# A change to a kernel

A Trainium2 kernel in raw Bass. Each change is traced through the code before it is run; then its result is given, and at the end why.

## The inputs

From the reference program:

~~~python
kernel_name = 'mk_xattn_ffn_d1_seqx_r8_95a137'
~~~

The reference program's inputs, by name, type and shape:

~~~text
x: float32 [4, 256, 128]
ctx_1024: float32 [4, 64, 128]
L0_xattn_Wq: float32 [128, 1024]
L0_xattn_Wk: float32 [128, 1024]
L0_xattn_Wv: float32 [128, 1024]
L0_xattn_Wo: float32 [1024, 128]
L0_ffn_router_w: float32 [32, 128]
L0_ffn_expert_weights: float32 [32, 128, 128]
~~~

## The kernel

This version passes the check below. Parts that the changes do not touch are left out, as marked.

~~~python
from contextlib import ExitStack
import numpy as np
import concourse.bass as bass
from concourse import mybir
F32 = mybir.dt.float32
F32R = mybir.dt.float32r
U32 = mybir.dt.uint32
ALU = mybir.AluOpType
ACT = mybir.ActivationFunctionType
AX = mybir.AxisListType
P = 128
B, N, D = 4, 256, 128
M = 64
H, DH = 16, 64
E = 32
NT = B * N // P
TB = N // P
C = H * DH // P
BANK = 512
EB = BANK // D
EC = E // EB
EPS = 1e-5
WARM_UP = 8
SCALE = DH ** -0.5
DVE_CHUNKS = (1, 3, 5, 7)
ND, NA = len(DVE_CHUNKS), EC - len(DVE_CHUNKS)
DVE_MERGED = 3
SUMMED_BY_PE = 2
FB = 4
LAG = 3
FILLS = [(what, b, half) for what, b in (("K", 0), ("G", 0), ("V", 0), ("U", 0),
                                         ("K", 2), ("G", 1), ("V", 2), ("U", 1),
                                         ("G", 2), ("U", 2), ("G", 3), ("U", 3)) for half in range(2)]
assert len(FILLS) == LAG * EC and len(FILLS) % FB == 0
def dve_fills(n):
    return sum(what != "U" for what, _, _ in FILLS[:n])
def filled(what, b):
    return FILLS.index((what, b, 1)) + 1
def build(nc, x, xT, ctxT, wk, wqT, wv, wo, rwT, we, ident_d, sel_d, iota_d, out):
    with ExitStack() as ctx:
        def sb(name, shape, dt=F32):
            return ctx.enter_context(nc.sbuf_tensor(name, shape, dt))
        def sem(name):
            return ctx.enter_context(nc.semaphore(name))
        x_in = sb("x_in", [P, NT, D])
        ctx_t = sb("ctx_t", [P, B, M])
        wk_sb = sb("wk_sb", [P, H * DH])
        wq_sb = sb("wq_sb", [P, C, P])
        wv_sb = sb("wv_sb", [P, H * DH])
        wo_sb = sb("wo_sb", [P, C, D])
        rw_sb = sb("rw_sb", [P, E])
        we_sb = sb("we_sb", [P, E * D])
        we_hi = sb("we_hi", [P, E * D], F32R)
        we_lo = sb("we_lo", [P, E * D], F32R)
        ident = sb("ident", [P, P])
        sel_in = sb("sel_in", [2 * H, H * M])
        sel = sb("sel", [2 * H, H * M], F32R)
        iota = sb("iota", [P, E])
        warm = sb("warm", [P, 1])
        zeros = sb("zeros", [P, P])
        kt_bd = sb("kt_bd", [P, C, B, 2 * M])
        vt_bd = sb("vt_bd", [P, C, B, 2 * M])
        g_hi = sb("g_hi", [P, B, H * M], F32R)
        g_lo = sb("g_lo", [P, B, H * M], F32R)
        u_sb = sb("u_sb", [P, B, C, D])
        wq_sum = sb("wq_sum", [P, C])
        wq_mean = sb("wq_mean", [P, C])
        xin_hi = sb("xin_hi", [P, NT, P], F32R)
        xin_lo = sb("xin_lo", [P, NT, P], F32R)
        mhalf = sb("mhalf", [P, NT])
        st1 = sb("st1", [P, NT, 6])
        mv1 = sb("mv1", [P, NT, 2])
        ve1 = sb("ve1", [P, NT])
        rstd1 = sb("rstd1", [P, NT])
        nmax = sb("nmax", [P, 2, H])
        nmax_hl = sb("nmax_hl", [P, 2, 2 * H], F32R)
        nmaxT = sb("nmaxT", [2 * H, 2, P], F32R)
        prob = sb("prob", [P, 2, H, M])
# ... lines 79 to 100 left out
        acc = sb("acc", [P, 2, 2, D])
        abuf = [w[:, n * BANK:(n + 1) * BANK] for w in (wk_sb, wv_sb) for n in range(2)]
        pacc = sb("pacc", [P, 2, BANK])
        pfold = sb("pfold", [P, 2 * D])
        psum2 = sb("psum2", [P, 2, D])
        o_sb = x_in
        xin_t = x1
        sim = ctx.enter_context(nc.psum_tensor("sim", [P, 2 * BANK], F32))
        attn_ps, misc_ps, *slot_ps = [
            ctx.enter_context(nc.psum_tensor(n, [P, BANK], F32))
            for n in ("attn_ps", "misc_ps", *(f"slot{n}_ps" for n in range(FB)))]
        maxT_ps = misc_ps[0:2 * H, 0:P]
        xnT_ps = misc_ps[:, P:2 * P]
# ... lines 114 to 117 left out
        out_stored = sem("out_stored")
        zeroed = sem("zeroed")
        zeros_ready = sem("zeros_ready")
        sel_ready = sem("sel_ready")
        fill_ready = sem("fill_ready")
        fill_act = sem("fill_act")
        fill_dve = sem("fill_dve")
        stats1 = sem("stats1")
        ve1_ready = sem("ve1_ready")
        rstd1_ready = sem("rstd1_ready")
        wq_summed = sem("wq_summed")
        wq_mean_done = sem("wq_mean_done")
        wq_ready = [sem("wq0_ready"), sem("wq1_ready")]
        xin_hi_ready = sem("xin_hi_ready")
        xin_lo_ready = sem("xin_lo_ready")
# ... lines 133 to 172 left out
        banks_summed = sem("banks_summed")
        half_merged = sem("half_merged")
        acc_merged = sem("acc_merged")
        o_ready = sem("o_ready")
        block = ctx.enter_context(nc.Block())
        def in_dve(k):
            return k // EC * ND + sum(c < k % EC for c in DVE_CHUNKS)
        def banks_of_pool(j):
            return NA - SUMMED_BY_PE * (j == NT - 1)
        def in_act(k):
            return k - in_dve(k)
        def centre_wq(engine, wait_ge, n):
            w = slice(n * C // 2, (n + 1) * C // 2)
            wait_ge(wq_mean_done, n + 1)
            engine.tensor_tensor(wq_sb[:, w, :], wq_sb[:, w, :],
                                 wq_mean[:, w].unsqueeze(2).broadcast_to([P, C // 2, D]),
                                 ALU.subtract).then_inc(wq_ready[n], 1)
        def steps():
            for i in range(NT + LAG):
                yield (i, *(0 <= i - d < NT for d in (0, 1, 2, LAG)))
        @block.sync
        def _(sp):
            sp.dma_start(ctx_t[:, :, :], ctxT).then_inc(ld["ctx"], 16)
            for n in range(2):
                w = slice(n * C // 2, (n + 1) * C // 2)
                sp.dma_start(wq_sb[:, w, :], wqT[:, w, :]).then_inc(ld[f"wq{n}"], 16)
                if n == 0:
                    w = slice(H * DH // 2, H * DH)
                    sp.dma_start(wk_sb[:, w], wk[:, w]).then_inc(ld["wk1"], 16)
            sp.dma_start(xin_t[:, 0:4, :], xT[:, 0:4, :]).then_inc(ld["xT0"], 16)
            sp.dma_start(x_in[:, 0:4, :], x[:, 0:4, :]).then_inc(ld["x0"], 16)
            sp.dma_start(wv_sb[:, :], wv).then_inc(ld["wv"], 16)
            sp.dma_start(wo_sb[:, :, :], wo).then_inc(ld["wo"], 16)
            sp.dma_start(ident[:, :], ident_d).then_inc(ld["ident"], 16)
            sp.dma_start(sel_in[:, :], sel_d).then_inc(ld["sel"], 16)
            sp.dma_start(xin_t[:, 4:8, :], xT[:, 4:8, :]).then_inc(ld["xT1"], 16)
            sp.dma_start(x_in[:, 4:8, :], x[:, 4:8, :]).then_inc(ld["x1"], 16)
            sp.dma_start(iota[:, :], iota_d).then_inc(ld["iota"], 16)
            sp.dma_start(rw_sb[:, :], rwT).then_inc(ld["rw"], 16)
            for n in range(4):
                w = slice(n * E * D // 4, (n + 1) * E * D // 4)
                sp.dma_start(we_sb[:, w], we[:, w]).then_inc(ld[f"we{n}"], 16)
            for j in range(NT):
                sp.wait_ge(o_ready, j + 1)
                sp.dma_start(out[:, j, :], o_sb[:, j, :]).then_inc(out_stored, 16)
            sp.wait_ge(out_stored, 16 * NT)
        @block.tensor
        def _(pe):
            def fill(n):
                what, b, half = FILLS[n]
                ps = slot_ps[n % FB]
                if n >= FB:
                    pe.wait_ge(fill_act, n - FB + 1)
                    pe.wait_ge(fill_dve, dve_fills(n - FB + 1))
                if what == "K" and b == 0:
                    if half == 0:
                        pe.wait_ge(ld["ctx"], 16)
                    pe.wait_ge(ld[f"wk{half}"], 16)
                if what == "G":
                    n = FILLS.index(("K", b // 2 * 2, half)) + 1
                    pe.wait_ge(fill_act, n)
                    pe.wait_ge(fill_dve, dve_fills(n))
                if what == "G" and b == 0:
                    pe.wait_ge(wq_ready[half], 1)
                if what == "V" and b == 0 and half == 0:
                    pe.wait_ge(ld["wv"], 16)
                if what == "U":
                    n = FILLS.index(("V", b // 2 * 2, half)) + 1
                    pe.wait_ge(fill_act, n)
                    pe.wait_ge(fill_dve, dve_fills(n))
                if what == "U" and b == 0:
                    pe.wait_ge(ld["wo"], 16)
                for q in range(4):
                    c = 4 * half + q
                    if what in "KV":
                        w = wk_sb if what == "K" else wv_sb
                        lhs, rhs = w[:, c * P:(c + 1) * P], ctx_t[:, b:b + 2, :]
                    elif what == "G":
                        lhs, rhs = wq_sb[:, c, :], kt_bd[:, c, b, :]
                    else:
                        lhs, rhs = vt_bd[:, c, b, :], wo_sb[:, c, :]
                    mm = nc.tensor.matmul(ps[:, q * P:(q + 1) * P], lhs, rhs, start=True, stop=True)
                mm.then_inc(fill_ready, 1)
            def scores(i):
                b = i // TB
                if i:
                    pe.wait_ge(exp_done, i)
                if i % TB == 0:
                    pe.wait_ge(fill_dve, dve_fills(filled("G", b)))
                if i % 4 == 0:
                    pe.wait_ge(xin_lo_ready, i // 4 + 1)
                for s in range(2):
                    w = slice(s * BANK, (s + 1) * BANK)
                    nc.tensor.matmul(sim[:, w], xin_hi[:, i, :], g_hi[:, b, w], start=True, stop=False)
                    nc.tensor.matmul(sim[:, w], xin_hi[:, i, :], g_lo[:, b, w], start=False, stop=False)
                    mm = nc.tensor.matmul(sim[:, w], xin_lo[:, i, :], g_hi[:, b, w], start=False, stop=True)
                mm.then_inc(sim_ready, 1)
            def turn_max(i):
                pe.wait_ge(nmax_ready, i + 1)
                if i == 0:
                    pe.wait_ge(ld["ident"], 16)
                if i >= 2:
                    pe.wait_ge(logits_copied, i - 1)
                nc.tensor.transpose(maxT_ps, nmax_hl[:, i % 2, :].bitcast(F32), ident[:, :]).then_inc(nmaxT_ready, 1)
            def subtract_max(i):
                pe.wait_ge(nmaxT_copied, i + 1)
                if i == 0:
                    pe.wait_ge(sel_ready, 1)
                for s in range(2):
                    w = slice(s * BANK, (s + 1) * BANK)
                    mm = nc.tensor.matmul(sim[:, w], nmaxT[:, i % 2, :], sel[:, w], start=False, stop=True,
                                          skip_group_check=True)
                mm.then_inc(shifted, 1)
            def turn_attn(i, half):
                if half == 0:
                    pe.wait_ge(norm_done, i + 1)
                if 2 * i + half >= 1:
                    pe.wait_ge(attnT_copied, 2 * i + half)
                for q in range(4):
                    c = 4 * half + q
                    mm = nc.tensor.transpose(attn_ps[:, q * P:(q + 1) * P],
                                             prob[:, i % 2, 2 * c:2 * c + 2, :], ident[:, :])
                mm.then_inc(attnT_ready, 1)
            def attend(i):
                pe.wait_ge(attnT_copied, 2 * i + 2)
                if i:
                    pe.wait_ge(x1_done, i)
                if i % TB == 0:
                    pe.wait_ge(fill_act, filled("U", i // TB))
                for c in range(C):
                    mm = nc.tensor.matmul(av_ps, at[:, i % 2, c, :], u_sb[:, i // TB, c, :],
                                          start=(c == 0), stop=(c == C - 1))
                mm.then_inc(av_ready, 1)
            def turn_xn(i):
                pe.wait_ge(xn_ready, i + 1)
                if i + 1 < NT:
                    pe.wait_ge(nmaxT_copied, i + 2)
                if i:
                    pe.wait_ge(logits_copied, i)
                nc.tensor.transpose(xnT_ps, xn[:, i % 2, :], ident[:, :]).then_inc(xnT_ready, 1)
            def router(i):
                pe.wait_ge(xt_hi_ready, i + 1)
                if i == 0:
                    pe.wait_ge(ld["rw"], 16)
                nc.tensor.matmul(logits_ps, xt[:, i % 2, :], rw_sb[:, :], start=True, stop=True).then_inc(logits_ready, 1)
            def slot(i, c):
                if i < LAG:
                    return fill(EC * i + c)
                j = i - LAG
                if j >= NT:
                    return
                k = EC * j + c
                if c == 0:
                    pe.wait_ge(xt_split, j + 1)
                if k < EC and k % 2 == 0:
                    pe.wait_ge(we_lo_ready, k // 2 + 1)
                if k < FB:
                    n = len(FILLS) - FB + k + 1
                    pe.wait_ge(fill_act, n)
                    pe.wait_ge(fill_dve, dve_fills(n))
                elif (k - FB) % EC in DVE_CHUNKS:
                    pe.wait_ge(acc_step, EB * in_dve(k - FB + 1))
                else:
                    pe.wait_ge(act_weighed, in_act(k - FB + 1))
                o = slot_ps[k % FB][:, :]
                w = slice(c * BANK, (c + 1) * BANK)
                nc.tensor.matmul(o, xt_hi[:, j % 2, :], we_hi[:, w], start=True, stop=False)
                nc.tensor.matmul(o, xt_hi[:, j % 2, :], we_lo[:, w], start=False, stop=False)
                nc.tensor.matmul(o, xt_lo[:, j % 2, :], we_hi[:, w], start=False,
                                 stop=True).then_inc(ffn_ready, 1)
            def sum_banks():
                for n in range(NA * NT - SUMMED_BY_PE, NA * NT):
                    pe.wait_ge(act_weighed, n + 1)
                    for q in range(EB):
                        mm = nc.tensor.matmul(attn_ps[:, 0:D], ident[:, :], abuf[n % len(abuf)][:, q * D:(q + 1) * D],
                                              start=(n == NA * NT - SUMMED_BY_PE and q == 0),
                                              stop=(n == NA * NT - 1 and q == EB - 1))
                mm.then_inc(banks_summed, 1)
            for i, tile0, tile1, tile2, experts in steps():
                if i == 0:
                    pe.wait_ge(zeros_ready, 1)
                    for _ in range(WARM_UP):
                        nc.tensor.matmul(slot_ps[0][:, 0:P], zeros[:, :], zeros[:, :], start=True, stop=True)
                    slot(0, 0)
                    slot(0, 1)
# ... lines 358 to 427 left out
        def _(dve):
            def mean_wq(n):
                w = slice(n * C // 2, (n + 1) * C // 2)
                dve.wait_ge(ld[f"wq{n}"], 16)
                nc.vector.tensor_reduce(wq_sum[:, w], wq_sb[:, w, :], AX.X, ALU.add).then_inc(wq_summed, 1)
                dve.wait_ge(wq_summed, n + 1)
                nc.vector.tensor_scalar(wq_mean[:, w], wq_sum[:, w], 1.0 / D, None, ALU.mult).then_inc(wq_mean_done, 1)
            def variance_1(q):
                dve.wait_ge(ld[f"x{q}"], 16)
                for t in range(4 * q, 4 * q + 4):
                    nc.vector.bn_stats(st1[:, t, :], x_in[:, t, :]).then_inc(stats1, 1)
                for t in range(4 * q, 4 * q + 4):
                    dve.wait_ge(stats1, 4 * q + t + 1)
                    nc.vector.bn_aggr(mv1[:, t, :], st1[:, t, :]).then_inc(stats1, 1)
                dve.wait_ge(stats1, 8 * q + 8)
                nc.vector.tensor_scalar(ve1[:, 4 * q:4 * q + 4], mv1[:, 4 * q:4 * q + 4, 1], EPS, SCALE ** -2,
                                        ALU.add, ALU.mult).then_inc(ve1_ready, 1)
            def rest_x(q):
                dve.wait_ge(xin_hi_ready, q + 1)
                t = slice(4 * q, 4 * q + 4)
                nc.vector.tensor_tensor(xin_lo[:, t, :], xin_t[:, t, :], xin_hi[:, t, :].bitcast(F32),
                                        ALU.subtract).then_inc(xin_lo_ready, 1)
            def max_of(i):
                dve.wait_ge(sim_ready, i + 1)
                nc.vector.tensor_reduce(nmax[:, i % 2, :], sim[:, :].rearrange("p (h k) -> p h k", h=H),
                                        AX.X, ALU.max, negate=True).then_inc(nmax_done, 1)
            def max_hi(i):
                dve.wait_ge(nmax_done, i + 1)
                if i >= 2:
                    dve.wait_ge(nmaxT_ready, i - 1)
                nc.vector.tensor_copy(nmax_hl[:, i % 2, 0:H], nmax[:, i % 2, :]).then_inc(nmax_hi_done, 1)
            def max_lo(i):
                dve.wait_ge(nmax_hi_done, i + 1)
                nc.vector.tensor_tensor(nmax_hl[:, i % 2, H:2 * H], nmax[:, i % 2, :],
                                        nmax_hl[:, i % 2, 0:H].bitcast(F32), ALU.subtract).then_inc(nmax_ready, 1)
            def sum_of(i):
                dve.wait_ge(exp_done, i + 1)
                nc.vector.tensor_reduce(psum_h[:, i % 2, :], prob[:, i % 2, :, :], AX.X, ALU.add).then_inc(sum_done, 1)
            def sum_inverse(i):
                dve.wait_ge(sum_done, i + 1)
                if i >= 2:
                    dve.wait_ge(norm_done, i - 1)
                nc.vector.reciprocal(rsum_h[:, i % 2, :], psum_h[:, i % 2, :]).then_inc(rsum_ready, 1)
            def residual(i):
                dve.wait_ge(av_ready, i + 1)
                nc.vector.tensor_tensor(x1[:, i, :], av_ps, x_in[:, i, :], ALU.add).then_inc(x1_done, 1)
            def stats_2(i):
                dve.wait_ge(x1_done, i + 1)
                nc.vector.bn_stats(st2[:, i, :], x1[:, i, :]).then_inc(stats2, 1)
            def aggregate_2(i):
                dve.wait_ge(stats2, 2 * i + 1)
                nc.vector.bn_aggr(mv2[:, i, :], st2[:, i, :]).then_inc(stats2, 1)
            def variance_2(i):
                dve.wait_ge(stats2, 2 * i + 2)
                nc.vector.tensor_scalar(ve2[:, i:i + 1], mv2[:, i, 1:2], EPS, None, ALU.add).then_inc(ve2_ready, 1)
            def apply_norm_2(i):
                dve.wait_ge(rstd2_ready, i + 1)
                if i >= 2:
                    dve.wait_ge(xnT_ready, i - 1)
                nc.vector.tensor_scalar(xn[:, i % 2, :], x1[:, i, :], mv2[:, i, 0:1], rstd2[:, i:i + 1],
                                        ALU.subtract, ALU.mult).then_inc(xn_ready, 1)
            def rest_xt(i):
                dve.wait_ge(xt_hi_ready, i + 1)
                if i >= 2:
                    dve.wait_ge(ffn_ready, EC * (i - 1))
                nc.vector.tensor_tensor(xt_lo[:, i % 2, :], xt[:, i % 2, :], xt_hi[:, i % 2, :].bitcast(F32),
                                        ALU.subtract).then_inc(xt_split, 1)
            def top_values(i):
                dve.wait_ge(logits_copied, i + 1)
                nc.vector.max(top8[:, i % 2, :], lg[:, i % 2, :]).then_inc(top_done, 1)
            def minus_top(i):
                dve.wait_ge(top_done, i + 1)
                nc.vector.tensor_scalar(ntop[:, i % 2, :], top8[:, i % 2, 0:1], -1.0, None, ALU.mult).then_inc(ntop_ready, 1)
            def top_places(i):
                nc.vector.max_index(idx8[:, i % 2, :], top8[:, i % 2, :], lg[:, i % 2, :]).then_inc(idx_done, 1)
            def mask_first(i):
                dve.wait_ge(idx_done, i + 1)
                nc.vector.tensor_scalar(m1[:, i % 2, :], iota[:, :], idx8[:, i % 2, 0:1], None,
                                        ALU.is_equal).then_inc(m1_done, 1)
            def mask_both(i):
                dve.wait_ge(m1_done, i + 1)
                nc.vector.scalar_tensor_tensor(m12[:, i % 2, :], iota[:, :], idx8[:, i % 2, 1:2], m1[:, i % 2, :],
                                               ALU.is_equal, ALU.add).then_inc(m12_done, 1)
            def weight_scale(i):
                dve.wait_ge(el_ready, i + 1)
                nc.vector.reciprocal(er[:, i % 2, :], es[:, i % 2, :]).then_inc(er_done, 1)
            def weights(i):
                p = i % 2
                dve.wait_ge(er_done, i + 1)
                dve.wait_ge(m12_done, i + 1)
                if i >= 2:
                    dve.wait_ge(act_weighed, NA * (i - 1))
                nc.vector.scalar_tensor_tensor(wt[:, p, :], el[:, p, :], er[:, p, 0:1], m12[:, p, :],
                                               ALU.mult, ALU.mult).then_inc(w_ready, 1)
            def slot(i, c, *quarters):
                if i < LAG:
                    if 0 in quarters:
                        fill(EC * i + c)
                    return
                j = i - LAG
                if j >= NT or c not in DVE_CHUNKS:
                    return
                k = EC * j + c
                for q in quarters:
                    n = EB * in_dve(k) + q
                    first = n - EB * in_dve(EC * j)
                    if q == 0:
                        dve.wait_ge(ffn_ready, k + 1)
                    if first == 0:
                        dve.wait_ge(w_ready, j + 1)
                        if j >= 2:
                            dve.wait_ge(acc_merged, j - 1)
                    if first >= 2:
                        dve.wait_ge(acc_step, n - 1)
                    y = slot_ps[k % FB][:, q * D:(q + 1) * D]
                    w = wt[:, j % 2, EB * c + q:EB * c + q + 1]
                    if first == 1:
                        ins = nc.vector.tensor_scalar(acc[:, j % 2, 1, :], y, w, None, ALU.mult)
                    else:
                        chain = acc[:, j % 2, n % 2, :]
                        before = x1[:, j, :] if first == 0 else chain
                        ins = nc.vector.scalar_tensor_tensor(chain, y, w, before, ALU.mult, ALU.add)
                    ins.then_inc(acc_step, 1)
            def merge(j):
                dve.wait_ge(folded, 2 * j + 2)
                dve.wait_ge(acc_step, EB * ND * (j + 1) - 1)
                nc.vector.tensor_tensor(psum2[:, 1, :], psum2[:, 0, :], acc[:, j % 2, 0, :],
                                        ALU.add).then_inc(acc_merged, 1)
                dve.wait_ge(acc_step, EB * ND * (j + 1))
                rest = acc[:, j % 2, 1, :]
                if j == NT - 1:
                    dve.wait_ge(banks_summed, 1)
                    nc.vector.tensor_tensor(pfold[:, 0:D], attn_ps[:, 0:D], rest, ALU.add).then_inc(half_merged, 1)
                    dve.wait_ge(half_merged, 1)
                    rest = pfold[:, 0:D]
                dve.wait_ge(acc_merged, j + 1)
                nc.vector.tensor_tensor(o_sb[:, j, :], psum2[:, 1, :], rest, ALU.add).then_inc(o_ready, 1)
            def fill(n):
                what, b, half = FILLS[n]
                ps = slot_ps[n % FB]
                c = slice(4 * half, 4 * half + 4)
                if what in "KV":
                    dst = kt_bd if what == "K" else vt_bd
                    dve.wait_ge(fill_ready, n + 1)
                    nc.vector.tensor_copy(dst[M:P, c, b:b + 2, M:2 * M],
                                          ps[M:P, :].rearrange("p (c b k) -> p c b k", c=4, b=2)
                                          ).then_inc(fill_dve, 1)
                if what == "G":
                    w = slice(half * BANK, (half + 1) * BANK)
                    dve.wait_ge(fill_act, n + 1)
                    nc.vector.tensor_tensor(g_lo[:, b, w], ps[:, :], g_hi[:, b, w].bitcast(F32),
                                            ALU.subtract).then_inc(fill_dve, 1)
            def round_experts(n):
                dve.wait_ge(ld[f"we{n}"], 16)
                w = slice(n * E * D // 4, (n + 1) * E * D // 4)
                nc.vector.tensor_copy(we_hi[:, w], we_sb[:, w]).then_inc(we_hi_ready, 1)
            for i, tile0, tile1, tile2, experts in steps():
                if i == 0:
                    nc.vector.memset(zeros[:, :], 0.0).then_inc(zeros_ready, 1)
                    nc.vector.memset(vt_bd[M:P, :, :, 0:M], 0.0)
                    mean_wq(0)
                    centre_wq(nc.vector, dve.wait_ge, 0)
                    mean_wq(1)
                    slot(0, 0, 0)
                    slot(0, 1, 0)
                    variance_1(0)
                    rest_x(0)
                    slot(0, 2, 0)
                    slot(0, 3, 0)
                    slot(0, 4, 0)
                    slot(0, 5, 0)
                    max_of(0)
                    max_hi(0)
                    max_lo(0)
                    continue
                if i == 1:
                    slot(1, 0, 0)
                    slot(1, 1, 0)
                    sum_of(0)
                    sum_inverse(0)
                    slot(1, 2, 0)
                    max_of(1)
                    max_hi(1)
                    max_lo(1)
                    slot(1, 3, 0)
                    slot(1, 4, 0)
                    variance_1(1)
                    round_experts(0)
                    slot(1, 5, 0)
                    sum_of(1)
                    sum_inverse(1)
                    residual(0)
# ... lines 620 to 622 left out
                    variance_2(0)
                    rest_x(1)
                    apply_norm_2(0)
                    continue
                if i == 2:
                    slot(2, 0, 0)
                    slot(2, 1, 0)
                    max_of(2)
                    max_hi(2)
                    max_lo(2)
                    rest_xt(0)
                    dve.wait_ge(ld["iota"], 16)
                    top_values(0)
                    minus_top(0)
                    top_places(0)
                    mask_first(0)
                    mask_both(0)
                    slot(2, 4, 0)
                    slot(2, 5, 0)
                    sum_of(2)
                    residual(1)
                    sum_inverse(2)
                    stats_2(1)
                    round_experts(2)
                    aggregate_2(1)
                    variance_2(1)
                    weight_scale(0)
                    weights(0)
                    apply_norm_2(1)
                    round_experts(3)
                    continue
                slot(i, 0, 0, 1, 2, 3)
                if tile0:
                    max_of(i)
                slot(i, 1, 0)
                if tile0:
# ... lines 659 to 708 left out
        def _(act):
            w = slice(0, H * DH // 2)
            act.dma_start(wk_sb[:, w], wk[:, w]).then_inc(ld["wk0"], 16)
            def round_x(q):
                act.wait_ge(ld[f"xT{q}"], 16)
                nc.scalar.activation(xin_hi[:, 4 * q:4 * q + 4, :], xin_t[:, 4 * q:4 * q + 4, :],
                                     ACT.Copy).then_inc(xin_hi_ready, 1)
            def copy_maxT(i):
                act.wait_ge(nmaxT_ready, i + 1)
                if i >= 2:
                    act.wait_ge(shifted, i - 1)
                nc.scalar.activation(nmaxT[:, i % 2, :], maxT_ps, ACT.Copy).then_inc(nmaxT_copied, 1)
            def exponentials(i):
                act.wait_ge(shifted, i + 1)
                act.wait_ge(rstd1_ready, i // 4 + 1)
                if i >= 2:
                    act.wait_ge(attnT_ready, 2 * (i - 1))
                nc.scalar.activation(prob[:, i % 2, :, :], sim[:, :].rearrange("p (h k) -> p h k", h=H),
                                     ACT.Exp, scale=rstd1[:, i:i + 1]).then_inc(exp_done, 1)
            def copy_attnT(i, half):
                act.wait_ge(attnT_ready, 2 * i + half + 1)
                if i >= 2:
                    act.wait_ge(av_ready, i - 1)
                nc.scalar.activation(at[:, i % 2, 4 * half:4 * half + 4, :],
                                     attn_ps[:, :].rearrange("p (c n) -> p c n", c=4),
                                     ACT.Copy).then_inc(attnT_copied, 1)
            def copy_xnT(i):
                act.wait_ge(xnT_ready, i + 1)
                if i >= 2:
                    act.wait_ge(xt_split, i - 1)
                    act.wait_ge(logits_ready, i - 1)
                    act.wait_ge(ffn_ready, EC * (i - 1))
                nc.scalar.activation(xt[:, i % 2, :], xnT_ps, ACT.Copy).then_inc(xt_ready, 1)
                nc.scalar.activation(xt_hi[:, i % 2, :], xnT_ps, ACT.Copy).then_inc(xt_hi_ready, 1)
            def copy_logits(i):
                act.wait_ge(logits_ready, i + 1)
                if i >= 2:
                    act.wait_ge(idx_done, i - 1)
                nc.scalar.activation(lg[:, i % 2, :], logits_ps, ACT.Copy).then_inc(logits_copied, 1)
            def router_exp(i):
                act.wait_ge(ntop_ready, i + 1)
                act.wait_ge(logits_copied, i + 1)
                if i >= 2:
                    act.wait_ge(w_ready, i - 1)
                nc.scalar.activation(el[:, i % 2, :], lg[:, i % 2, :], ACT.Exp, bias=ntop[:, i % 2, 0:1],
                                     accum_out=es[:, i % 2, 0:1]).then_inc(el_ready, 1)
            def slot(i, c):
                if i < LAG:
                    return fill(EC * i + c)
                j = i - LAG
                if j >= NT or c in DVE_CHUNKS:
                    return
                k = EC * j + c
                n = in_act(k)
                act.wait_ge(ffn_ready, k + 1)
                act.wait_ge(w_ready, j + 1)
                if n >= len(abuf):
                    before = n - len(abuf)
                    act.wait_ge(pool_added, (NA - 1) * (before // NA) + max(before % NA, 1))
                for q in range(EB):
                    e = EB * c + q
                    ins = nc.scalar.activation(abuf[n % len(abuf)][:, q * D:(q + 1) * D],
                                               slot_ps[k % FB][:, q * D:(q + 1) * D], ACT.Copy,
                                               scale=wt[:, j % 2, e:e + 1])
                ins.then_inc(act_weighed, 1)
            def fill(n):
                what, b, half = FILLS[n]
                ps = slot_ps[n % FB]
                c = slice(4 * half, 4 * half + 4)
                w = slice(half * BANK, (half + 1) * BANK)
                if n == 0:
                    act.wait_ge(zeroed, 3)
                if what == "V" and n == FILLS.index(("V", 0, 0)):
                    act.wait_ge(zeroed, 4)
                act.wait_ge(fill_ready, n + 1)
                if what in "KV":
                    dst = kt_bd if what == "K" else vt_bd
                    ins = nc.scalar.activation(dst[0:M, c, b:b + 2, 0:M],
                                               ps[0:M, :].rearrange("p (c b k) -> p c b k", c=4, b=2), ACT.Copy)
                elif what == "G":
                    ins = nc.scalar.activation(g_hi[:, b, w], ps[:, :], ACT.Copy)
                else:
                    ins = nc.scalar.activation(u_sb[:, b, c, :], ps[:, :].rearrange("p (c d) -> p c d", c=4), ACT.Copy)
                ins.then_inc(fill_act, 1)
            act.wait_ge(zeroed, 1)
            nc.scalar.activation(warm[:, :], mhalf[:, 0:1], ACT.Exp)
            for i, tile0, tile1, tile2, experts in steps():
                if i == 0:
                    slot(0, 0)
                    slot(0, 1)
                    round_x(0)
                    slot(0, 2)
                    slot(0, 3)
                    slot(0, 4)
                    slot(0, 5)
                    act.wait_ge(ld["sel"], 16)
                    nc.scalar.activation(sel[:, :], sel_in[:, :], ACT.Copy).then_inc(sel_ready, 1)
                    slot(0, 6)
                    slot(0, 7)
# ... lines 808 to 851 left out
                    copy_attnT(i - 1, 1)
                if tile0:
                    copy_maxT(i)
                slot(i, 2)
                slot(i, 3)
                if tile0:
                    exponentials(i)
                if tile2:
                    router_exp(i - 2)
                slot(i, 4)
                slot(i, 5)
                slot(i, 6)
                slot(i, 7)
        @block.gpsimd
        def _(pool):
            nc.gpsimd.memset(mhalf[:, :], -0.5).then_inc(zeroed, 1)
            pool.wait_ge(zeroed, 1)
            nc.gpsimd.memset(kt_bd[0:M, :, :, M:2 * M], 0.0).then_inc(zeroed, 1)
            pool.wait_ge(zeroed, 2)
            nc.gpsimd.memset(kt_bd[M:P, :, :, 0:M], 0.0).then_inc(zeroed, 1)
            pool.wait_ge(zeroed, 3)
            def rstd_1(q):
                pool.wait_ge(ve1_ready, q + 1)
                nc.gpsimd.tensor_tensor(rstd1[:, 4 * q:4 * q + 4], ve1[:, 4 * q:4 * q + 4], mhalf[:, 0:4],
                                        ALU.pow).then_inc(rstd1_ready, 1)
            def rest_experts(n):
                pool.wait_ge(we_hi_ready, n + 1)
                w = slice(n * E * D // 4, (n + 1) * E * D // 4)
                nc.gpsimd.tensor_tensor(we_lo[:, w], we_sb[:, w], we_hi[:, w].bitcast(F32),
                                        ALU.subtract).then_inc(we_lo_ready, 1)
            def normalise_probs(i):
                pool.wait_ge(rsum_ready, i + 1)
                nc.gpsimd.tensor_tensor(prob[:, i % 2, :, :], prob[:, i % 2, :, :],
                                        rsum_h[:, i % 2, :].unsqueeze(2).broadcast_to([P, H, M]),
                                        ALU.mult).then_inc(norm_done, 1)
            def rstd_2(i):
                pool.wait_ge(ve2_ready, i + 1)
                nc.gpsimd.tensor_tensor(rstd2[:, i:i + 1], ve2[:, i:i + 1], mhalf[:, 0:1],
                                        ALU.pow).then_inc(rstd2_ready, 1)
            def slot(i, c):
                j = i - LAG
                if not 0 <= j < NT or c in DVE_CHUNKS:
                    return
                n = in_act(EC * j + c)
                m = n % NA
                if m >= banks_of_pool(j):
                    return
                if m == 0:
                    return
                pool.wait_ge(act_weighed, n + 1)
                if m == 1:
                    before = abuf[(n - 1) % len(abuf)]
                else:
                    pool.wait_ge(pool_added, (NA - 1) * j + m - 1)
                    before = pacc[:, m % 2, :]
                nc.gpsimd.tensor_tensor(pacc[:, (m + 1) % 2, :], before, abuf[n % len(abuf)],
                                        ALU.add).then_inc(pool_added, 1)
            def fold(j):
                banks = banks_of_pool(j)
                pool.wait_ge(pool_added, (NA - 1) * j + banks - 1)
                a = pacc[:, banks % 2, :]
                nc.gpsimd.tensor_tensor(pfold[:, :], a[:, 0:2 * D], a[:, 2 * D:4 * D], ALU.add).then_inc(folded, 1)
                pool.wait_ge(folded, 2 * j + 1)
                if j > NT - DVE_MERGED:
                    pool.wait_ge(acc_merged, j)
                nc.gpsimd.tensor_tensor(psum2[:, 0, :], pfold[:, 0:D], pfold[:, D:2 * D], ALU.add).then_inc(folded, 1)
            def merge(j):
                pool.wait_ge(acc_step, EB * ND * (j + 1))
                nc.gpsimd.tensor_tensor(psum2[:, 1, :], acc[:, j % 2, 0, :], acc[:, j % 2, 1, :], ALU.add).then_inc(acc_merged, 1)
                pool.wait_ge(acc_merged, j + 1)
                pool.wait_ge(folded, 2 * j + 2)
                nc.gpsimd.tensor_tensor(o_sb[:, j, :], psum2[:, 0, :], psum2[:, 1, :], ALU.add).then_inc(o_ready, 1)
            nc.gpsimd.memset(vt_bd[0:M, :, :, M:2 * M], 0.0).then_inc(zeroed, 1)
            pool.wait_ge(zeroed, 4)
            centre_wq(nc.gpsimd, pool.wait_ge, 1)
            rstd_1(0)
            for i, tile0, tile1, tile2, experts in steps():
                slot(i, 0)
                slot(i, 1)
                slot(i, 2)
                slot(i, 3)
                if tile1:
                    rstd_2(i - 1)
                if tile0:
                    normalise_probs(i)
                if i < LAG:
                    rest_experts(i)
                if i == 1:
                    rstd_1(1)
                slot(i, 4)
                slot(i, 5)
# ... lines 943 to 950 left out
_OUT = (B, N, D)
def kernel(**inputs):
# ... lines 953 to 955 left out
    laid = {
# ... lines 957 to 966 left out
        "sel": np.tile(np.repeat(np.eye(H, dtype=np.float32), M, axis=1), (2, 1)),
        "iota": np.tile(np.arange(E, dtype=np.float32), (P, 1)),
# ... lines 969 to 971 left out
    for name, v in laid.items():
        v = np.ascontiguousarray(v)
        arrays[f"in_{name}"] = v
        args.append(nc.dram_tensor(f"in_{name}", v.shape, mybir.dt.from_np(v.dtype), kind="ExternalInput").ap())
    args.append(nc.dram_tensor("out_0", (P, NT, D), F32, kind="ExternalOutput").ap())
    build(nc, *args)
    r = _run(nc, [arrays], core_ids=[0])
    got = r.results[0]["out_0"]
    return got.transpose(1, 0, 2).reshape(_OUT)
~~~

## The check

Each version is built for the chip and then run in the instruction-level simulator with its race detector on. The run must end, and the outputs must be finite and agree with the reference within bounds. A version can fail by a data race, a semaphore race, a deadlock, NaN or inf, wrong values, a read of memory that it has not written, or a refusal by the build. The simulator fills memory that was never written with NaN and refuses most reads of bytes that still belong to an earlier tile.

## Change 1, to the kernel above

~~~diff
--- before.py
+++ after.py
@@ -28,14 +28,21 @@
 SUMMED_BY_PE = 2
 FB = 4
 LAG = 3
-FILLS = [(what, b, half) for what, b in (("K", 0), ("G", 0), ("V", 0), ("U", 0),
-                                         ("K", 2), ("G", 1), ("V", 2), ("U", 1),
-                                         ("G", 2), ("U", 2), ("G", 3), ("U", 3)) for half in range(2)]
+FILLS = [("K", 0, 0), ("K", 0, 1), ("G", 0, 0, 0), ("G", 0, 0, 1), ("G", 0, 1, 0), ("G", 0, 1, 1), ("V", 0, 0), ("V", 0, 1),
+         ("U", 0, 0), ("U", 0, 1), ("K", 2, 0), ("K", 2, 1), ("V", 2, 0), ("V", 2, 1), ("U", 1, 0), ("U", 1, 1),
+         ("G", 2, 0, 0), ("G", 2, 0, 1), ("G", 2, 1, 0), ("G", 2, 1, 1), ("U", 2, 0), ("U", 2, 1), ("U", 3, 0), ("U", 3, 1)]
 assert len(FILLS) == LAG * EC and len(FILLS) % FB == 0
+assert all(n % 2 == 0 for n, f in enumerate(FILLS) if f[0] == "G" and f[3] == 0)
+def by_act(f):
+    return f[0] in "VUG" or (f[0] == "K" and f[2] == 0)
+def by_dve(f):
+    return f[0] in "VG" or (f[0] == "K" and f[2] == 1)
+def act_fills(n):
+    return sum(by_act(f) for f in FILLS[:n])
 def dve_fills(n):
-    return sum(what != "U" for what, _, _ in FILLS[:n])
+    return sum(by_dve(f) for f in FILLS[:n])
 def filled(what, b):
-    return FILLS.index((what, b, 1)) + 1
+    return FILLS.index((what, b // 2 * 2, 1, 1) if what == "G" else (what, b, 1)) + 1
 def build(nc, x, xT, ctxT, wk, wqT, wv, wo, rwT, we, ident_d, sel_d, iota_d, out):
     with ExitStack() as ctx:
         def sb(name, shape, dt=F32):
@@ -58,7 +65,7 @@
         iota = sb("iota", [P, E])
         warm = sb("warm", [P, 1])
         zeros = sb("zeros", [P, P])
-        kt_bd = sb("kt_bd", [P, C, B, 2 * M])
+        kt = sb("kt", [P, C, B, M])
         vt_bd = sb("vt_bd", [P, C, B, 2 * M])
         g_hi = sb("g_hi", [P, B, H * M], F32R)
         g_lo = sb("g_lo", [P, B, H * M], F32R)
@@ -187,6 +194,11 @@
             engine.tensor_tensor(wq_sb[:, w, :], wq_sb[:, w, :],
                                  wq_mean[:, w].unsqueeze(2).broadcast_to([P, C // 2, D]),
                                  ALU.subtract).then_inc(wq_ready[n], 1)
+        def g_pair(g, n):
+            _, b, half, head = FILLS[n]
+            return g[:, b:b + 2, half * BANK:(half + 1) * BANK].rearrange("p b (c h k) -> p b c h k", c=4, h=2)[:, :, :, head, :]
+        def g_bank(ps):
+            return ps[:, :].rearrange("p (c b k) -> p b c k", c=4, b=2)
         def steps():
             for i in range(NT + LAG):
                 yield (i, *(0 <= i - d < NT for d in (0, 1, 2, LAG)))
@@ -218,27 +230,43 @@
             sp.wait_ge(out_stored, 16 * NT)
         @block.tensor
         def _(pe):
+            def slot_free(n):
+                if n >= FB:
+                    pe.wait_ge(fill_act, act_fills(n - FB + 1))
+                    pe.wait_ge(fill_dve, dve_fills(n - FB + 1))
+            def fill_g(n):
+                _, b, half, head = FILLS[n]
+                if head == 1:
+                    return
+                slot_free(n + 1)
+                k = FILLS.index(("K", b, half)) + 1
+                pe.wait_ge(fill_act, act_fills(k))
+                pe.wait_ge(fill_dve, dve_fills(k))
+                if b == 0:
+                    pe.wait_ge(wq_ready[half], 1)
+                for q in range(4):
+                    c = 4 * half + q
+                    for head in range(2):
+                        rows = slice(head * DH, (head + 1) * DH)
+                        mm = nc.tensor.matmul(slot_ps[(n + head) % FB][:, q * P:(q + 1) * P],
+                                              wq_sb[rows, c, :], kt[rows, c, b:b + 2, :], start=True, stop=True)
+                        if q == 3:
+                            mm.then_inc(fill_ready, 1)
             def fill(n):
-                what, b, half = FILLS[n]
+                what, b, half = FILLS[n][:3]
+                if what == "G":
+                    return fill_g(n)
                 ps = slot_ps[n % FB]
-                if n >= FB:
-                    pe.wait_ge(fill_act, n - FB + 1)
-                    pe.wait_ge(fill_dve, dve_fills(n - FB + 1))
+                slot_free(n)
                 if what == "K" and b == 0:
                     if half == 0:
                         pe.wait_ge(ld["ctx"], 16)
                     pe.wait_ge(ld[f"wk{half}"], 16)
-                if what == "G":
-                    n = FILLS.index(("K", b // 2 * 2, half)) + 1
-                    pe.wait_ge(fill_act, n)
-                    pe.wait_ge(fill_dve, dve_fills(n))
-                if what == "G" and b == 0:
-                    pe.wait_ge(wq_ready[half], 1)
                 if what == "V" and b == 0 and half == 0:
                     pe.wait_ge(ld["wv"], 16)
                 if what == "U":
                     n = FILLS.index(("V", b // 2 * 2, half)) + 1
-                    pe.wait_ge(fill_act, n)
+                    pe.wait_ge(fill_act, act_fills(n))
                     pe.wait_ge(fill_dve, dve_fills(n))
                 if what == "U" and b == 0:
                     pe.wait_ge(ld["wo"], 16)
@@ -247,8 +275,6 @@
                     if what in "KV":
                         w = wk_sb if what == "K" else wv_sb
                         lhs, rhs = w[:, c * P:(c + 1) * P], ctx_t[:, b:b + 2, :]
-                    elif what == "G":
-                        lhs, rhs = wq_sb[:, c, :], kt_bd[:, c, b, :]
                     else:
                         lhs, rhs = vt_bd[:, c, b, :], wo_sb[:, c, :]
                     mm = nc.tensor.matmul(ps[:, q * P:(q + 1) * P], lhs, rhs, start=True, stop=True)
@@ -298,7 +324,7 @@
                 if i:
                     pe.wait_ge(x1_done, i)
                 if i % TB == 0:
-                    pe.wait_ge(fill_act, filled("U", i // TB))
+                    pe.wait_ge(fill_act, act_fills(filled("U", i // TB)))
                 for c in range(C):
                     mm = nc.tensor.matmul(av_ps, at[:, i % 2, c, :], u_sb[:, i // TB, c, :],
                                           start=(c == 0), stop=(c == C - 1))
@@ -328,7 +354,7 @@
                     pe.wait_ge(we_lo_ready, k // 2 + 1)
                 if k < FB:
                     n = len(FILLS) - FB + k + 1
-                    pe.wait_ge(fill_act, n)
+                    pe.wait_ge(fill_act, act_fills(n))
                     pe.wait_ge(fill_dve, dve_fills(n))
                 elif (k - FB) % EC in DVE_CHUNKS:
                     pe.wait_ge(acc_step, EB * in_dve(k - FB + 1))
@@ -563,19 +589,23 @@
                 dve.wait_ge(acc_merged, j + 1)
                 nc.vector.tensor_tensor(o_sb[:, j, :], psum2[:, 1, :], rest, ALU.add).then_inc(o_ready, 1)
             def fill(n):
-                what, b, half = FILLS[n]
+                what, b, half = FILLS[n][:3]
+                if not by_dve(FILLS[n]):
+                    return
                 ps = slot_ps[n % FB]
                 c = slice(4 * half, 4 * half + 4)
-                if what in "KV":
-                    dst = kt_bd if what == "K" else vt_bd
+                if what == "K":
                     dve.wait_ge(fill_ready, n + 1)
-                    nc.vector.tensor_copy(dst[M:P, c, b:b + 2, M:2 * M],
+                    nc.vector.tensor_copy(kt[:, c, b:b + 2, :], ps[:, :].rearrange("p (c b k) -> p c b k", c=4, b=2)
+                                          ).then_inc(fill_dve, 1)
+                elif what == "V":
+                    dve.wait_ge(fill_ready, n + 1)
+                    nc.vector.tensor_copy(vt_bd[M:P, c, b:b + 2, M:2 * M],
                                           ps[M:P, :].rearrange("p (c b k) -> p c b k", c=4, b=2)
                                           ).then_inc(fill_dve, 1)
-                if what == "G":
-                    w = slice(half * BANK, (half + 1) * BANK)
-                    dve.wait_ge(fill_act, n + 1)
-                    nc.vector.tensor_tensor(g_lo[:, b, w], ps[:, :], g_hi[:, b, w].bitcast(F32),
+                else:
+                    dve.wait_ge(fill_act, act_fills(n + 1))
+                    nc.vector.tensor_tensor(g_pair(g_lo, n), g_bank(ps), g_pair(g_hi, n).bitcast(F32),
                                             ALU.subtract).then_inc(fill_dve, 1)
             def round_experts(n):
                 dve.wait_ge(ld[f"we{n}"], 16)
@@ -599,6 +629,8 @@
                     max_of(0)
                     max_hi(0)
                     max_lo(0)
+                    slot(0, 6, 0)
+                    slot(0, 7, 0)
                     continue
                 if i == 1:
                     slot(1, 0, 0)
@@ -637,8 +669,8 @@
                     top_places(0)
                     mask_first(0)
                     mask_both(0)
-                    slot(2, 4, 0)
-                    slot(2, 5, 0)
+                    slot(2, 2, 0)
+                    slot(2, 3, 0)
                     sum_of(2)
                     residual(1)
                     sum_inverse(2)
@@ -772,21 +804,22 @@
                                                scale=wt[:, j % 2, e:e + 1])
                 ins.then_inc(act_weighed, 1)
             def fill(n):
-                what, b, half = FILLS[n]
+                what, b, half = FILLS[n][:3]
+                if not by_act(FILLS[n]):
+                    return
                 ps = slot_ps[n % FB]
                 c = slice(4 * half, 4 * half + 4)
-                w = slice(half * BANK, (half + 1) * BANK)
-                if n == 0:
-                    act.wait_ge(zeroed, 3)
-                if what == "V" and n == FILLS.index(("V", 0, 0)):
-                    act.wait_ge(zeroed, 4)
+                if n == FILLS.index(("V", 0, 0)):
+                    act.wait_ge(zeroed, 2)
                 act.wait_ge(fill_ready, n + 1)
-                if what in "KV":
-                    dst = kt_bd if what == "K" else vt_bd
-                    ins = nc.scalar.activation(dst[0:M, c, b:b + 2, 0:M],
+                if what == "K":
+                    ins = nc.scalar.activation(kt[:, c, b:b + 2, :], ps[:, :].rearrange("p (c b k) -> p c b k", c=4, b=2),
+                                               ACT.Copy)
+                elif what == "V":
+                    ins = nc.scalar.activation(vt_bd[0:M, c, b:b + 2, 0:M],
                                                ps[0:M, :].rearrange("p (c b k) -> p c b k", c=4, b=2), ACT.Copy)
                 elif what == "G":
-                    ins = nc.scalar.activation(g_hi[:, b, w], ps[:, :], ACT.Copy)
+                    ins = nc.scalar.activation(g_pair(g_hi, n), g_bank(ps), ACT.Copy)
                 else:
                     ins = nc.scalar.activation(u_sb[:, b, c, :], ps[:, :].rearrange("p (c d) -> p c d", c=4), ACT.Copy)
                 ins.then_inc(fill_act, 1)
@@ -866,10 +899,6 @@
         def _(pool):
             nc.gpsimd.memset(mhalf[:, :], -0.5).then_inc(zeroed, 1)
             pool.wait_ge(zeroed, 1)
-            nc.gpsimd.memset(kt_bd[0:M, :, :, M:2 * M], 0.0).then_inc(zeroed, 1)
-            pool.wait_ge(zeroed, 2)
-            nc.gpsimd.memset(kt_bd[M:P, :, :, 0:M], 0.0).then_inc(zeroed, 1)
-            pool.wait_ge(zeroed, 3)
             def rstd_1(q):
                 pool.wait_ge(ve1_ready, q + 1)
                 nc.gpsimd.tensor_tensor(rstd1[:, 4 * q:4 * q + 4], ve1[:, 4 * q:4 * q + 4], mhalf[:, 0:4],
@@ -922,7 +951,7 @@
                 pool.wait_ge(folded, 2 * j + 2)
                 nc.gpsimd.tensor_tensor(o_sb[:, j, :], psum2[:, 0, :], psum2[:, 1, :], ALU.add).then_inc(o_ready, 1)
             nc.gpsimd.memset(vt_bd[0:M, :, :, M:2 * M], 0.0).then_inc(zeroed, 1)
-            pool.wait_ge(zeroed, 4)
+            pool.wait_ge(zeroed, 2)
             centre_wq(nc.gpsimd, pool.wait_ge, 1)
             rstd_1(0)
             for i, tile0, tile1, tile2, experts in steps():
~~~

### Trace

1. Diff in order.
   - FILLS is reordered. Each G entry becomes (what, b, half, head) and covers two batches. `by_act`, `by_dve` and `act_fills` are new; `dve_fills` and `filled` change.
   - `kt_bd` [P,C,B,128] becomes `kt` [P,C,B,64].
   - `g_pair` and `g_bank` views are added.
   - PE: `slot_free` and `fill_g` are added. G matmuls use 64 rows and write two banks. Waits on `fill_act` go through `act_fills`, also in `attend` and the expert `slot`.
   - DVE: `fill` copies K half 1 whole, V's upper half, and G's remainder. Calls (0,6) and (0,7) are added; (2,4),(2,5) become (2,2),(2,3).
   - ACT: `fill` copies K half 0 whole, V's lower half, G and U. The `zeroed` threshold becomes 2.
   - Pool: two `kt_bd` memsets go, and the wait on `zeroed` 4 becomes 2.

2. Indices. 0,1 = K0; 2..5 = G0 (half 0 heads 0,1, then half 1 heads 0,1); 6,7 = V0; 8,9 = U0; 10,11 = K2; 12,13 = V2; 14,15 = U1; 16..19 = G2; 20,21 = U2; 22,23 = U3. That is 24 = 3*8. The G pairs start at 2, 4, 16 and 18, all even, so both asserts hold. `filled("G",1)` looks up ("G",0,1,1), index 5, giving 6. `filled("G",2)` gives 20, and `filled("U",0)` gives 10. No lookup misses.

3. Counts. `act_fills(1)=1`, `act_fills(2)=1`, `act_fills(6)=5`, `act_fills(10)=9`, total 22. `dve_fills(1)=0`, `dve_fills(2)=1`, `dve_fills(6)=5`, total 14 (2 K, 8 G, 4 V). DVE calls that increment: 1..5, 6, 7, then 11, 12, 13 through `slot(1,3..5)`, then 16, 17, 18, 19. That is 5+2+3+4 = 14, in index order. Each of the two semaphores has one incrementing engine, so no wait can be met by a different increment. A wait for 0 is met at once.

4. Are banks free before G overwrites them? For n=2, `slot_free(3)` waits for nothing; banks 2 and 3 are new. For n=4, `slot_free(5)` waits act 1, dve 1: fills 0 and 1 are evacuated from banks 0 and 1. For n=16, it covers fills 0..13, so banks 0 and 1 (fills 12, 13) are free. For n=18, it covers 0..15. V at n=6 waits for fills 0..2, where 2 is bank 2's last tenant. Experts k=0..3 wait for fills 20+k. Closed.

5. Does `fill_ready` count full banks? The q==3 matmul of head 0 raises it to n+1 and that of head 1 to n+2. By then head 0 has written all four quarters of its bank, and the Trainium skill's page on TensorE states that matmuls complete in program order. ACT's `fill_ready, n + 1` is exact. The empty `fill` for head 1 neither increments nor skips a count.

6. Two row tiles in flight: rows 0:64 go to bank n, rows 64:128 to bank n+1. The Trainium skill's page on PSUM warns that different row tiles must not write one bank at once. Within a pair, each bank receives only one row tile. Pair 4 takes banks 0 and 1, last written by full K matmuls, whose readers are waited for. No collision. Every matmul has start=True and accumulates nothing, so clearing a bank's bits does no harm.

7. Values. K's output rows are (head, dh) of chunk c, so `kt[rows, c, b:b+2, :]` with `wq_sb[rows, c, :]` contracts 64 values of one head, which the zeroed block diagonal did before. The output column is q*128 + b*64 + k. `g_bank` reads it as (b,c,k), with steps 64, 128, 1. `g_pair` addresses b step 1024, c step 128, head*64, k. That gives half*512 + c*128 + head*64 + k, the old layout of G and the layout of `sim` by head. Shapes are [128,2,4,64] on both sides.

8. Legality. Both matmul operands start at partition 0 or 64 with 64 rows, matching each other. Output is 128 fp32 columns in one bank. The DVE `tensor_tensor` has three free dims on each operand; `tensor_copy` to `vt_bd` already uses three, and the scalar-operand page names a layout of three 3-D patterns. It has one PSUM input, so the limit of one holds. The bitcast keeps the element size. Writes go to SBUF.

9. Who writes `kt` before it is read? Half 0 by ACT: fill 2 waits act 1. Half 1 by DVE: fill 4 waits dve 1. K2 at 10,11: fills 16 and 18 wait `act_fills(11)` and `dve_fills(12)`. All 128 partitions are written by whole-bank copies, so no zeros are needed and the removed memsets have no reader left.

10. `zeroed` now reaches 1 (`mhalf`) and 2 (`vt_bd` lower zeros). ACT waits for 2 at n=6, before its V copy's increment, and U on PE waits for that increment. DVE's memset of `vt_bd[M:P]` precedes its V copy, whose increment U also awaits. No printed wait asks for 3 or 4 any more.

11. Are g_hi/g_lo complete at `scores(0)`? It waits fill_dve 5, i.e. DVE's fill 5, and each DVE G waits for ACT's copy. Tile 2 (b=1) asks for 5 as well. Tile 4 asks for `dve_fills(20)`=14. Fine.

12. Deadlock in trip 0. DVE issues 1..5, then `max_of(0)`, then 6,7. `scores(0)` needs fills 4 and 5, so PE must issue slot(0,4) before it. That PE line is left out. DVE and ACT both take slots up to (0,5) before tile 0 work, which fits but does not prove it. Fill 8 (U0) needs DVE's fill 6, after `max_lo(0)`, which needs only `scores(0)`, a trip earlier by the visible ordering of trips.

13. `attend(0)` now needs ACT fill 9, slot(1,1). DVE takes `residual(0)` at the end of trip 1, after slot(1,5), so PE and ACT probably have it by then; the lines are left out. Fill 15 needs DVE fill 11 after `max_lo(1)`: the same position as before.

14. Trip 2. Fill 22 in slot(2,6) needs `dve_fills(19)`, i.e. DVE's slot(2,2), issued after `mask_both(0)`, hence after `logits_copied` 1 and PE's `router(0)`. Previously fill 22 needed DVE only through fill 17. A cycle arises if `router(0)` is issued after slot(2,6). ACT's steady loop has `router_exp(i - 2)` before slot 4, which points to an early router, but the trip 2 lines of PE are left out. Fill 16 needs DVE's fill 13, already at the end of trip 1 and before `sum_of(1)`; no cycle.

15. Aliases: `abuf` over wk_sb and wv_sb is first written after `ffn_ready` 1, later on PE than fill 13. Safe.

16. Weighing. No fault follows from the printed lines. The riskiest new access is the pair of 64-row G matmuls into banks n and n+1, closed by `slot_free(n + 1)`. The residual risk is a cycle through the unprinted PE order of trips 0 to 2. A pass is the forecast.

Verdict before the run: it passes the check (chance of passing: 84 in 100).

### Result

The version passed the check. It also gave the right result on a Trainium2 chip.

## Why change 1 passed

A near version deadlocked:

~~~text
DeadlockException: Deadlock detected!
simulate(): machine quiescent with 30 timeline(s) still parked — deadlock:
  core 0 I-1607: parked on SemWait { wait: SyncWait { sync_type: semaphore, id: 123, ant_name: Some("fill_ready"), wait_mode: sem_ge_imm, wait_value: Some(9), wait_reg: None }, receive_overhead_ns: 8 }
  core 0 I-161: parked on SemWait { wait: SyncWait { sync_type: semaphore, id: 125, ant_name: Some("fill_dve"), wait_mode: sem_ge_imm, wait_value: Some(6), wait_reg: None }, receive_overhead_ns: 12 }
[cut]
~~~

From that version to this one (the hunks that bear on the fault; 3 others are left out):

~~~diff
--- before.py
+++ after.py
@@ -632,4 +630,6 @@
                     max_hi(0)
                     max_lo(0)
+                    slot(0, 6, 0)
+                    slot(0, 7, 0)
                     continue
                 if i == 1:
@@ -670,6 +670,6 @@
                     mask_first(0)
                     mask_both(0)
-                    slot(2, 4, 0)
-                    slot(2, 5, 0)
+                    slot(2, 2, 0)
+                    slot(2, 3, 0)
                     sum_of(2)
                     residual(1)
~~~

The change is safest or weakest in the hand-placed DVE calls: each fill with `by_dve` true needs its own `slot(...)` call, because PE waits on counts from `dve_fills`. Here the calls cover fills 1 to 5, 6 and 7, 11 to 13, and 16 to 19: 5 + 2 + 3 + 4 = 14, equal to `dve_fills(24)`.

The near version lacked `slot(0, 6, 0)` and `slot(0, 7, 0)`, so DVE never copied its half of V0, fills 6 and 7. `fill_dve` stood at 5. U0, fill 8, waits for `dve_fills(7)` = 6, which matches I-161, parked on `fill_dve` 6 (likely PE in that fill). I-1607, parked on `fill_ready` 9, is likely ACT waiting for fill 8. DVE's next increment would be fill 11, which needs `fill_ready` 12 and so fill 8 first.

The moved calls matter too. With `slot(2, 4, 0)` and `slot(2, 5, 0)`, DVE visits fills 20 and 21, which are U and return, and skips 18 and 19. The count would end at 12, while fill 22 waits for `dve_fills(19)` = 13 (not run alone).

The deciding rule comes from the code and the message: a threshold counted over the table needs a producing call for each entry counted.

The trace in hindsight. The forecast was right. Step 3 decided it: it listed the DVE calls and matched their 14 increments, in order, with `dve_fills`. Steps 12, 13 and 14 rested on the left-out PE order of trips 0 to 2 and on guesses from the ACT and DVE order; the completed run settles that no cycle arises there in the simulator. The correct result on the chip agrees for that run. Step 3 did not say that the added and moved calls are what complete the count. The near version's run shows this for the added calls; for the moved ones it follows from the code.

To carry over. When a fill table is reordered or its split between engines changes, list each engine's hand-placed calls by fill index and compare their increments with every counted threshold, since an entry without a call leaves the count short and can leave PE waiting for ever.
